# A change to a kernel

A Trainium2 kernel in raw Bass. Each change is traced through the code before it is run; then its result is given, and at the end why.

## The inputs

The reference program's inputs, by name, type and shape:

~~~text
x: float32 [6250, 64]
src: int32 [200000]
dst: int32 [200000]
edge_attr_64: float32 [200000, 64]
edge_weight: float32 [200000]
L0_gnn_weights: float32 [5]
L0_gnn_Wgcn: float32 [64, 64]
L0_gnn_bgcn: float32 [64]
L0_gnn_Wsage_s: float32 [64, 64]
L0_gnn_Wsage_n: float32 [64, 64]
L0_gnn_bsage: float32 [64]
L0_gnn_gin_eps: float32 []
L0_gnn_Wgin: float32 [64, 64]
L0_gnn_bgin: float32 [64]
L0_gnn_Wgc1: float32 [64, 64]
L0_gnn_Wgc2: float32 [64, 64]
L0_gnn_bgc: float32 [64]
L0_gnn_Wedge: float32 [64, 64]
L0_gnn_bedge: float32 [64]
~~~

## The kernel

This version passes the check below. Parts that the changes do not touch are left out, as marked.

~~~python
from contextlib import ExitStack
import concourse.bass as bass
import numpy as np
from concourse import mybir
F32 = mybir.dt.float32
BF16 = mybir.dt.bfloat16
I32 = mybir.dt.int32
U32 = mybir.dt.uint32
ALU = mybir.AluOpType
ACT = mybir.ActivationFunctionType
AX = mybir.AxisListType
P = 128
N, D = 6250, 64
E = 200000
TILES = 8
CHUNK = P * TILES
CHUNKS = -(-E // CHUNK)
LAST_START = E - CHUNK
LAST_OLD = (CHUNKS - 1) * CHUNK - LAST_START
UNROLL = 4
STEPS = CHUNKS // UNROLL
EARLY = 20
LATE = CHUNKS - EARLY
LATE_STEPS = LATE // UNROLL
WINDOW = 48
WINDOWS = -(-N // WINDOW)
NT = -(-N // P)
NPAD = P * NT
# ... lines 29 to 40 stand in the diff
    with ctx:
        def sb(name, shape, dt=F32):
            return ctx.enter_context(nc.sbuf_tensor(name, shape, dt))
        def pb(name, shape):
            return ctx.enter_context(nc.psum_tensor(name, shape, F32))
        def sem(name):
            return ctx.enter_context(nc.semaphore(name))
        table = nc.dram_tensor("node_table", [NPAD, TROW], F32, kind="Internal").ap()
        LOW, HIGH = P, CHUNKS - P
        groups = ((0, P), (1, HIGH))
        sums = sb("sums", [P, 2, SUMS])
# ... lines 52 to 55 left out
        row_w = area[:, 4 * CHUNK:6 * CHUNK].rearrange("p (g e) -> p g e", g=2)
        attr = sb("attr", [P, UNROLL, TILES, D])
        FEATS, HOTS = UNROLL * TILES * BLOCK, UNROLL * TILES * 3 * WINDOW
        ring = sb("ring", [P, FEATS + HOTS])
        feat = ring[:, 0:FEATS].rearrange("p (u j b) -> p u j b", u=UNROLL, b=BLOCK)
# ... lines 61 to 66 stand in the diff
        unfit = sb("unfit", [P, 2])
        unfit_any = sb("unfit_any", [P, 1])
        fits = sb("fits", [P, 1])
        base = sb("base", [P, 2])
        base_row = sb("base_row", [1, CHUNKS], I32)
        passes = sb("passes", [1, 1], I32)
        e_src = sb("e_src", [P, CHUNKS + UNROLL, TILES], U32)
        e_dst = sb("e_dst", [P, CHUNKS, TILES])
        e_win = sb("e_win", [P, CHUNKS, TILES], BF16)
# ... lines 76 to 101 stand in the diff
        inv_count = sb("inv_count", [P, NT])
        table_sb = sb("table_sb", [P, NT, TROW])
        idx = sb("idx", [P, UNROLL, TILES], U32)
        wroot = sb("wroot", [P, UNROLL, TILES])
# ... lines 106 to 109 left out
        sizes = (2 * TILES * D, TILES * D, TILES * 3 * WINDOW, CHUNK, TILES * NT)
        ends = np.cumsum(sizes).tolist()
        early = sb("early", [P, ends[-1]])
        feat_e, attr_e, hot_e, high_e, low_e = (early[:, b - n:b] for b, n in zip(ends, sizes))
# ... lines 114 to 120 stand in the diff
        eps_sb = sb("eps_sb", [P, 1])
        eps_ln = sb("eps_ln", [P, 1])
        gin_scale = sb("gin_scale", [P, 1])
        W_node = sb("W_node", [D + 1, D])
        W_sum = sb("W_sum", [P, D])
        W_pair = sb("W_pair", [P, 2, D])
        h_node = parts_h[:, :].rearrange("p (t d) -> p t d", d=D)
        h = ring[:, 0:NT * D].rearrange("p (t d) -> p t d", d=D)
        h_tmp = ring[:, NT * D:(NT + 4 * GROUP) * D].rearrange("p (k t d) -> p k t d", k=4, d=D)
        squares = attr_flat[:, 0:2 * GROUP * D].rearrange("p (s t d) -> p s t d", s=2, d=D)
        mean = sb("mean", [P, NT])
# ... lines 132 to 146 stand in the diff
        dve_chain, pass_step = sem("dve_chain"), sem("pass_step")
        pool_chain = sem("pool_chain")
        unfit_ready, unfit_counted = sem("unfit_ready"), sem("unfit_counted")
# ... lines 150 to 159 stand in the diff
        node_product, node_taken = sem("node_product"), sem("node_taken")
        staged = sem("staged")
        gathered = [sem(f"gathered{u}") for u in range(UNROLL)]
        attr_loaded = [sem(f"attr_loaded{u}") for u in range(UNROLL)]
        hot_made, wroot_ready, hots_ready = sem("hot_made"), sem("wroot_ready"), sem("hots_ready")
        summed_in = sem("summed_in")
        relu_ready = sem("relu_ready")
        chunk_product = sem("chunk_product")
        early_idx_loaded, early_gathered = sem("early_idx_loaded"), sem("early_gathered")
        src_all_loaded, attr_e_loaded = sem("src_all_loaded"), sem("attr_e_loaded")
        distance_ready, high_ready = sem("distance_ready"), sem("high_ready")
        roots_product, early_chain, early_copied = sem("roots_product"), sem("early_chain"), sem("early_copied")
        early_summed, early_hots_ready = sem("early_summed"), sem("early_hots_ready")
        early_relu_ready, early_product, early_added = sem("early_relu_ready"), sem("early_product"), sem("early_added")
        added = sem("added")
        weights_mixed = sem("weights_mixed")
        out_product, out_taken = sem("out_product"), sem("out_taken")
        centred, squared, var_ready, root_ready = sem("centred"), sem("squared"), sem("var_ready"), sem("root_ready")
        out_ready, stored = sem("out_ready"), sem("stored")
# ... lines 179 to 187 stand in the diff
            return flip_ps[(q - 1) % 2].rearrange("p (j c) -> p j c", j=4)[:, :, 0:n]
        def first_windows(eng, c, n):
            return nc.values_load_multi_w_load_instructions(
                base_row[0:1, bass.ds(c, n)], engines=(eng.engine,), min_val=0, max_val=N - 1,
                skip_runtime_bounds_check_because="destinations are nodes")[1]
        def window_at(first, v):
            return nc.s_assert_within(first + v * WINDOW, 0, NPAD,
                                      skip_runtime_bounds_check_because="first is 0 in all passes but the first")
# ... lines 196 to 205 left out
        ROWS_LOADED = 4 * 16
        def node_rows(t, rows):
# ... lines 208 to 210 left out
            rest = N - full * NT
            return ((v[0:cut], rows[0:cut]), (v[cut:full], rows[cut:full]),
                    (t[full * NT:N, :].rearrange("(p t) d -> p t d", p=1), rows[full:full + 1, 0:rest]))
        X_LOADED = 3 * 16
        @block.sync
        def _(sp):
            sp.dma_start(early_idx.bitcast(I32), src[0:EARLY * CHUNK].rearrange(
                "(c p j) -> p c j", p=P, j=TILES)).then_inc(early_idx_loaded, 16)
            load_rows(sp, dst, raw_dst, dst_loaded)
            load_rows(sp, src, raw_src, src_loaded)
# ... lines 221 to 232 stand in the diff
            sp.wait_ge(base_stored, 1)
            n_pass = sp.value_load(passes[0:1, 0:1], min_val=1, max_val=WINDOWS)
            with sp.Fori(0, n_pass) as v:
                def load_attributes(i, u):
                    start = (i * UNROLL + u + EARLY) * CHUNK
                    if u == UNROLL - 1:
                        start = nc.s_assert_within(
                            start - (i // (LATE_STEPS - 1)) * ((CHUNKS - 1) * CHUNK - LAST_START), min_val=0,
                            max_val=LAST_START, skip_runtime_bounds_check_because="the last chunk is moved back")
                    sp.wait_ge(relu_ready, v * LATE + i * UNROLL + u + 1)
                    sp.dma_start(attr[:, u, :, :].rearrange("p j d -> p (j d)"),
                                 edge_attr[bass.ds(start, CHUNK), :].rearrange(
                                     "(p j) d -> p (j d)", p=P)).then_inc(attr_loaded[u], 16)
                with sp.Fori(0, EARLY) as i:
# ... lines 247 to 253 stand in the diff
                            sp.wait_ge(early_relu_ready, v * EARLY + i + 1)
                            sp.dma_start(attr_e.rearrange("p j d -> p (j d)"),
                                         edge_attr[bass.ds(i * CHUNK, CHUNK), :].rearrange(
                                             "(p j) d -> p (j d)", p=P)).then_inc(attr_e_loaded, 16)
# ... lines 258 to 260 left out
            full, rest = N // NT, N % NT
# ... lines 262 to 275 left out
        def _(pool):
            nc.gpsimd.memset(ident[:], 0.0).then_inc(pool_chain, 1)
            nc.gpsimd.memset(row_far[:], 0.0).then_inc(pool_chain, 1)
            nc.gpsimd.memset(ones[:], 1.0).then_inc(consts, 1)
            pool.wait_ge(pool_chain, 2)
            nc.gpsimd.affine_select(out=ident[:], in_=ident[:], compare_op=ALU.not_equal, fill=1.0, base=0,
                                    pattern=[[-1, P]], channel_multiplier=1).then_inc(consts, 1)
            nc.gpsimd.affine_select(out=row_far[:, 0:LAST_OLD], in_=row_far[:, 0:LAST_OLD], compare_op=ALU.not_equal,
                                    fill=FAR, base=-(HIGH - 1), pattern=[[0, LAST_OLD]],
# ... lines 285 to 292 stand in the diff
                    nc.gpsimd.indirect_dma_start(
                        out=early_x[:, c, j], out_offset=None, in_=x,
                        in_offset=bass.IndirectOffsetOnAxis(ap=early_idx[:, c, j:j + 1], axis=0),
                    ).then_inc(early_gathered, 16)
                if c == 0:
                    nc.gpsimd.iota(root_part[:, NT:NT + 1], [[0, 1]], base=0, channel_multiplier=1,
                                   allow_small_or_imprecise_dtypes=True).then_inc(consts, 1)
                    nc.gpsimd.iota(minus_mid[:], [[0, 1]], base=-(NT // 2), channel_multiplier=-NT,
                                   allow_small_or_imprecise_dtypes=True).then_inc(consts, 1)
                    nc.gpsimd.memset(table_sb[:, :, D:TROW], 0.0).then_inc(pad_x, 1)
# ... lines 303 to 306 left out
            n_pass = pool.value_load(passes[0:1, 0:1], min_val=1, max_val=WINDOWS)
# ... lines 308 to 320 left out
        def _(act):
            load_rows(act, edge_weight, row_w, w_loaded)
            for k, W in enumerate((Wgcn, Wsage_s, Wsage_n, Wgin, Wgc1, Wgc2, Wedge)):
                for half in range(2):
                    act.dma_start(W_in[half * D:(half + 1) * D, k, :], W).then_inc(small_loaded, 16)
            for k, b in enumerate((bgcn, bsage, bgin, bgc, bedge)):
# ... lines 327 to 332 stand in the diff
                    act.wait_ge(src_loaded, ROWS_LOADED)
                    for g, n in groups:
                        nc.scalar.copy(row_src[0:n, g], raw_src[0:n, g]).then_inc(rows_ready, 1)
                for g, n in groups:
                    for half in range(TILES // 4):
# ... lines 338 to 391 stand in the diff
                            act.wait_ge(early_summed, v * EARLY + i + 1)
                            nc.scalar.activation(feat_e[:, :, 0:D], attr_e, ACT.Relu).then_inc(early_relu_ready, 1)
                with act.Fori(0, EARLY) as i:
                    act.wait_ge(src_all_loaded, (v * EARLY + i + 1) * 16)
                    nc.scalar.activation(high_e, src_all, ACT.Square, bias=minus_mid[:]).then_inc(distance_ready, 1)
                    act.wait_ge(early_product, v * EARLY + i + 1)
                    nc.scalar.copy(feat_e[:, :, D:2 * D], early_x[:, i]).then_inc(early_copied, 1)
# ... lines 399 to 404 stand in the diff
                    nc.scalar.activation(squares[:, g % 2], h[:, g * GROUP:(g + 1) * GROUP], ACT.Square).then_inc(squared, 1)
                if g > 0:
                    tiles = slice((g - 1) * GROUP, g * GROUP)
                    act.wait_ge(var_ready, g)
                    nc.scalar.activation(deg_root[:, tiles], var[:, tiles], ACT.Sqrt, bias=eps_ln[:], scale=1.0 / D
                                         ).then_inc(root_ready, 1)
        @block.vector
        def _(dve):
            chain = [0]
            def link(ins):
# ... lines 415 to 427 stand in the diff
            for g, n in groups:
                nc.vector.tensor_reduce(out=least[0:n, g:g + 1], in_=raw_dst[0:n, g], axis=AX.X, op=ALU.min)
                last = nc.vector.tensor_reduce(out=most[0:n, g:g + 1], in_=raw_dst[0:n, g], axis=AX.X, op=ALU.max)
            link(last)
            link(nc.vector.tensor_tensor(out=unfit[:], in0=most[:], in1=least[:], op=ALU.subtract))
            link(nc.vector.tensor_scalar(unfit[:], unfit[:], WINDOW - 0.5, None, ALU.is_gt))
            nc.vector.tensor_reduce(out=unfit_any[:], in_=unfit[:], axis=AX.X, op=ALU.max).then_inc(unfit_ready, 1)
# ... lines 435 to 440 left out
            nc.vector.scalar_tensor_tensor(out=row_dst[0:HIGH, 1], in0=raw_dst[0:HIGH, 1], scalar=base[0:HIGH, 1:2],
                                           in1=row_far[0:HIGH], op0=ALU.subtract, op1=ALU.add).then_inc(base_ready, 1)
            dve.wait_ge(base_flipped, 1)
            nc.vector.tensor_copy(base_row[:], misc_ps[0:1, P:P + CHUNKS]).then_inc(base_stored, 1)
            q = 0
            for g, n in groups:
                for half in range(TILES // 4):
                    q += 1
# ... lines 449 to 502 stand in the diff
            lo, hi = slice(0, D), slice(D, P)
            def scaled(to, of, by):
                return nc.vector.tensor_scalar(to, of, by, None, ALU.mult)
# ... lines 506 to 517 left out
            plus(W_node[lo], W_in[lo, GC1], mix_sb[lo, 3:4])
            link(plus(W_node[D:D + 1], b_in[D:D + 1, 2], mix_sb[D:D + 1, 2:3]))
            nc.vector.tensor_tensor(out=W_node[lo], in0=W_node[lo], in1=ident[lo, 0:D], op=ALU.add)
# ... lines 521 to 536 stand in the diff
            nc.vector.tensor_copy(table_sb[:, :, D:D + 1], inv_root[:, :].unsqueeze(2)).then_inc(table_ready, 1)
            dve.wait_ge(sums_zeroed, 2)
# ... lines 539 to 545 stand in the diff
                        c = i * UNROLL + u + EARLY
                        it = v * LATE + i * UNROLL + u
                        turn = v * LATE_STEPS + i + 1
# ... lines 549 to 552 left out
                        dve.wait_ge(gathered[u], turn * (16 * TILES))
                        nc.vector.tensor_tensor(out=wroot[:, u], in0=e_w[:, c], in1=feat[:, u, :, 2 * D],
                                                op=ALU.mult).then_inc(wroot_ready, 1)
# ... lines 556 to 560 left out
                    def add(u):
# ... lines 562 to 577 left out
                    if early:
                        first, = first_windows(dve, i, 1)
# ... lines 580 to 582 left out
                def add_sums(acc, first, done):
                    to = bass.ds(window_at(first, v), WINDOW)
# ... lines 585 to 599 left out
                    def then(ins):
                        steps[0] += 1
                        ins.then_inc(early_chain, 1)
                        dve.wait_ge(early_chain, count + steps[0])
# ... lines 604 to 627 left out
            def combine(g):
                tiles, s = slice(g * GROUP, (g + 1) * GROUP), g % 2
# ... lines 630 to 642 left out
            def scale(g):
                tiles = slice(g * GROUP, (g + 1) * GROUP)
# ... lines 645 to 647 left out
            for g in range(GROUPS + 1):
                if g < GROUPS:
                    combine(g)
                if g > 0:
                    tiles = slice((g - 1) * GROUP, g * GROUP)
                    dve.wait_ge(squared, g)
                    nc.vector.tensor_reduce(out=var[:, tiles], in_=squares[:, (g - 1) % 2], axis=AX.X, op=ALU.add).then_inc(var_ready, 1)
                if g > 1:
                    scale(g - 2)
            scale(GROUPS - 1)
        @block.tensor
        def _(pe):
# ... lines 660 to 666 stand in the diff
            for g, n in groups:
                last = nc.tensor.transpose(misc_ps[0:1, P + g * P:P + g * P + n], base[0:n, g:g + 1], ident[0:n, 0:n])
            last.then_inc(base_flipped, 1)
            q = 0
            for k, rows in enumerate((row_dst, row_w, row_src)):
                if k == 1:
                    pe.wait_ge(w_loaded, ROWS_LOADED)
                for g, n in groups:
# ... lines 675 to 677 left out
                    for half in range(TILES // 4):
# ... lines 679 to 681 left out
                        elif q > DST_FLIPS + 2:
                            pe.wait_ge(flip_used, q - 2 - DST_FLIPS)
                        for j in range(4):
                            last = nc.tensor.transpose(flip_ps[(q - 1) % 2][:, j * P:j * P + n],
                                                       v[0:n, 4 * half + j], ident[0:n, 0:n])
# ... lines 687 to 729 stand in the diff
                        last = nc.tensor.matmul(to[:, 0:3 * WINDOW], features[:, j, 0:2 * D],
                                                hots[:, j].rearrange("p k n -> p (k n)"),
# ... lines 732 to 737 stand in the diff
                            last = nc.tensor.matmul(root_ps[:, j * (NT + 1):(j + 1) * (NT + 1)],
                                                    high_e[:, j:CHUNK:TILES], root_part[:, :], start=True, stop=True)
                        last.then_inc(roots_product, 1)
                    for u in range(UNROLL):
# ... lines 742 to 745 left out
                        segment_sums(acc_ps[u % 2], feat[:, u], hot[:, u]).then_inc(chunk_product, 1)
                        if early and u == 1:
                            pe.wait_ge(early_relu_ready, v * EARLY + i + 2)
                            pe.wait_ge(early_hots_ready, v * EARLY + i + 1)
                            pe.wait_ge(early_added, (v * EARLY + i + 1) * 3)
                            segment_sums(acc_e, feat_e, hot_e).then_inc(early_product, 1)
                with pe.Fori(0, EARLY) as i:
                    late_step(i, True)
                with pe.Fori(EARLY, LATE_STEPS) as i:
# ... lines 755 to 761 stand in the diff
                for k, to, W in ((0, sum_ps[g % 2], W_sum[:, :]), (1, pair_ps[g % 2], W_pair[:, :, :].rearrange("p a d -> p (a d)"))):
                    for n in range(GROUP):
                        t = g * GROUP + n
                        last = nc.tensor.matmul(to[:, n], sums[:, k, t:t + (P - 1) * NT + 1:NT], W, start=True, stop=True)
                last.then_inc(out_product, 1)
# ... lines 767 to 783 left out
~~~

## The check

Each version is built for the chip and then run in the instruction-level simulator with its race detector on. The run must end, and the outputs must be finite and agree with the reference within bounds. A version can fail by a data race, a semaphore race, a deadlock, NaN or inf, wrong values, a read of memory that it has not written, or a refusal by the build. The simulator fills memory that was never written with NaN and refuses most reads of bytes that still belong to an earlier tile. The race detector takes semaphore waits and drains, with what follows from them, as order. Queue order serves between TensorE's matmuls and transposes, except in the row-tile case below; on another engine it does not order a compute instruction's write after an earlier compute instruction's read, whatever the distance. It also counts as data races, when nothing orders them, two engines on one PSUM bank and 32-partition quadrant, reads included; two matmuls from different row tiles of one tiling mode into one bank and quadrant; and two Pool instructions in which different Q7 cores both read or both write the same 16 partitions, the cores being counted from each operand's start partition. A wait on an engine's compute instruction covers its earlier compute instructions. Most reads of SBUF or PSUM bytes last written under another tensor's name are refused, padding included.

## Change 1, to the kernel above

~~~diff
--- before.py
+++ after.py
@@ -29,12 +29,13 @@
 SUMS = NPAD + WINDOW
 TROW = D + 4
 BLOCK = D + TROW
-DEG_CHUNKS = 2
-DEG_SLOTS = 4
+BITS = WINDOW.bit_length()
+SHIFTED = NT + NT
+PAD = 1 << (BITS - 1)
 FAR = 1.0e6
 EPS = 1e-5
 GROUP = 7
-assert CHUNKS == STEPS * UNROLL and EARLY % UNROLL == 0 and EARLY <= LATE_STEPS and NT >= WINDOW and NT % GROUP == 0 and UNROLL == 2 * DEG_CHUNKS
+assert CHUNKS == STEPS * UNROLL and EARLY % UNROLL == 0 and EARLY <= LATE_STEPS and NT >= WINDOW and NT % GROUP == 0 and 2 * PAD > WINDOW
 def build(nc, x, src, dst, edge_attr, edge_weight, mix, Wgcn, bgcn, Wsage_s, Wsage_n, bsage,
           gin_eps, Wgin, bgin, Wgc1, Wgc2, bgc, Wedge, bedge, out):
     ctx = ExitStack()
@@ -61,6 +62,8 @@
         hot = ring[:, FEATS:FEATS + HOTS].rearrange("p (u j k n) -> p u j k n", u=UNROLL, k=3, n=WINDOW)
         attr_flat = attr[:, :, :, :].rearrange("p u j b -> p (u j b)")
         row_far = ring[:, SUMS + 12 * D:SUMS + 12 * D + CHUNK]
+        kept = ring[:, 0:CHUNK]
+        signs = ring[:, CHUNK:2 * CHUNK]
         row_dst = attr_flat[:, 0:2 * CHUNK].rearrange("p (g e) -> p g e", g=2)
         least = sb("least", [P, 2])
         most = sb("most", [P, 2])
@@ -76,26 +79,32 @@
         scratch = sb("scratch", [P, CHUNKS * TILES])
         e_tmp = scratch[:, :].rearrange("p (c j) -> p c j", j=TILES)
         e_w = sb("e_w", [P, CHUNKS, TILES])
-        assert NT * D * 2 == CHUNKS * TILES * 4
         parts_h = sb("parts_h", [P, NT * D])
-        w_parts = parts_h[:, :].bitcast(BF16).rearrange("p (c j k) -> p c j k", j=TILES, k=4)
         ident = sb("ident", [P, P])
         ones = sb("ones", [P, P])
         iota_b = sb("iota_b", [P, NT], BF16)
         minus_mid = sb("minus_mid", [P, 1])
         at = SUMS + 12 * D + CHUNK
-        iota_t = ring[:, at:at + WINDOW * DEG_CHUNKS * TILES // 2].bitcast(BF16).rearrange("p (n j) -> p n j", n=WINDOW)
-        at += WINDOW * DEG_CHUNKS * TILES // 2
         assert FEATS <= SUMS and at + EARLY * TILES <= FEATS + HOTS
         early_idx = ring[:, at:at + EARLY * TILES].bitcast(U32).rearrange("p (c j) -> p c j", j=TILES)
         win_off = sb("win_off", [P, 1])
         zero = sb("zero", [P, 1])
-        w_stage = sb("w_stage", [P, DEG_SLOTS, DEG_CHUNKS, TILES, 4], BF16)
-        hot_b = scratch[:, :].bitcast(BF16)[:, 0:DEG_SLOTS * WINDOW * DEG_CHUNKS * TILES].rearrange(
-            "p (s n j) -> p s n j", s=DEG_SLOTS, n=WINDOW)
-        deg_sum = ring[:, 0:SUMS]
-        deg_node = scratch[:, 0:2 * 4 * NT].rearrange("p (k t) -> p k t", t=NT)
-        deg_max = sb("deg_max", [P, NT, 2])
+        at = 2 * CHUNK
+        def piece(n):
+            nonlocal at
+            at += n
+            return ring[:, at - n:at]
+        slots, cuts, row_starts = piece(WINDOW), piece(WINDOW + 1), piece(P + 2)
+        at_least = piece(2 * (P + 2)).rearrange("p (g n) -> p g n", g=2)
+        row_hot = piece(2 * (P + 2)).rearrange("p (g n) -> p g n", g=2)
+        signed = piece(2 * (WINDOW + 1)).rearrange("p (g n) -> p g n", g=2)
+        at_node, row_no, rest, bit, bit_off = piece(2), piece(2), piece(2), piece(2 * BITS), piece(2 * BITS)
+        bit, bit_off = (t.rearrange("p (k g) -> p k g", g=2) for t in (bit, bit_off))
+        window_deg = piece(2 * 2 * 2 * (PAD + SHIFTED)).rearrange("p (s g k n) -> p s g k n", s=2, g=2, k=2)
+        unmoved = piece(2 * 2 * SHIFTED).rearrange("p (g k n) -> p g k n", g=2, k=2)
+        assert at <= SUMS
+        deg_node = scratch[:, 0:2 * NT].rearrange("p (k t) -> p k t", t=NT)
+        deg_max = sb("deg_max", [P, 2, NT])
         deg_root = sb("deg_root", [P, NT])
         root_part = sb("root_part", [P, NT + 1])
         inv_root = root_part[:, 0:NT]
@@ -114,7 +123,7 @@
         feat_e, attr_e, low_e = (t.rearrange("p (j n) -> p j n", j=TILES) for t in (feat_e, attr_e, low_e))
         hot_e = hot_e.rearrange("p (j k n) -> p j k n", j=TILES, k=3)
         src_all = high_e.bitcast(I32)
-        xT = early[0:D + 1, 0:2 * GROUP * P].rearrange("p (s c) -> p s c", s=2)
+        xT = sb("xT", [D + 1, P])
         W_in = ring[:, SUMS:SUMS + 7 * D].rearrange("p (k d) -> p k d", d=D)
         b_in = ring[0:D + 1, SUMS + 7 * D:SUMS + 12 * D].rearrange("p (k d) -> p k d", d=D)
         mix_sb = sb("mix_sb", [P, 5])
@@ -132,15 +141,16 @@
         var = sb("var", [P, NT])
         psum = pb("psum", [P, 8 * 512])
         bank = [psum[:, k * 512:(k + 1) * 512] for k in range(8)]
-        acc_ps, flip_ps, misc_ps, node_ps, deg_ps = bank[0:2], bank[2:4], bank[4], bank[5:7], bank[0:2] + bank[5:7]
+        acc_ps, flip_ps, misc_ps, x_ps, node_ps = bank[0:2], bank[2:4], bank[4], bank[2][0:D, 0:P], bank[3][:, 0:D]
         acc_e, root_ps = bank[7], bank[4]
-        x_ps = [psum[0:D, s * 1024:s * 1024 + GROUP * P] for s in range(2)]
+        w_ps = psum[:, 0:1024], psum[:, 5 * 512:7 * 512]
+        deg_ps = bank[7][:, 0:2 * NT].rearrange("p (k t) -> p k t", t=NT)
         sum_ps = [psum[:, s * 2048:s * 2048 + GROUP * D].rearrange("p (t c) -> p t c", c=D) for s in range(2)]
         pair_ps = [psum[:, s * 2048 + 512:s * 2048 + 512 + GROUP * 2 * D].rearrange("p (t c) -> p t c", c=2 * D)
                    for s in range(2)]
         dst_loaded, src_loaded, w_loaded = sem("dst_loaded"), sem("src_loaded"), sem("w_loaded")
         far_ready, pad_x, pair_zeroed, sums_zeroed = sem("far_ready"), sem("pad_x"), sem("pair_zeroed"), sem("sums_zeroed")
-        ones_part, deg_zeroed, zero_ready = sem("ones_part"), sem("deg_zeroed"), sem("zero_ready")
+        zero_ready = sem("zero_ready")
         x_loaded, small_loaded = sem("x_loaded"), sem("small_loaded")
         consts = sem("consts")
         gathers_begun, windows_set = sem("gathers_begun"), sem("windows_set")
@@ -150,10 +160,10 @@
         base_ready, base_flipped, base_stored = sem("base_ready"), sem("base_flipped"), sem("base_stored")
         rows_ready, flipped, flip_used = sem("rows_ready"), sem("flipped"), sem("flip_used")
         dst_flip_used = sem("dst_flip_used")
-        w_high, w_split = sem("w_high"), sem("w_split")
-        w_staged, src_wrapped = sem("w_staged"), sem("src_wrapped")
-        deg_summed, deg_turned = sem("deg_summed"), sem("deg_turned")
-        hot_b_ready, deg_product, deg_added = sem("hot_b_ready"), sem("deg_product"), sem("deg_added")
+        src_wrapped, w_lifted = sem("src_wrapped"), sem("w_lifted")
+        cuts_set, signs_summed = sem("cuts_set"), sem("signs_summed")
+        deg_chain, windows_moved = sem("deg_chain"), sem("windows_moved")
+        deg_product, deg_added = sem("deg_product"), sem("deg_added")
         root_in, root_out = sem("root_in"), sem("root_out")
         table_ready, table_stored = sem("table_ready"), sem("table_stored")
         x_flipped, x_flip_used, ones_row = sem("x_flipped"), sem("x_flip_used"), sem("ones_row")
@@ -179,9 +189,10 @@
         FLIPS = 3 * 2 * (TILES // 4)
         DST_FLIPS = FLIPS // 3
         GROUPS = NT // GROUP
+        ALONE = NT - LATE_STEPS
+        def node_tile(i):
+            return ALONE + i
         block = ctx.enter_context(nc.Block())
-        flat_w, flat_tmp = e_w[:, :, :].rearrange("p c j -> p (c j)"), scratch[:, :]
-        parts = w_parts[:, :, :, :].rearrange("p c j k -> p (c j) k")
         def flip_place(t, g, n, half):
             return t[:, g * P:g * P + n, 4 * half:4 * half + 4].rearrange("p c j -> p j c")
         def flip_of(q, n):
@@ -221,12 +232,6 @@
             sp.wait_ge(pad_x, 2)
             for of, to in node_rows(x, table_sb[:, :, 0:D]):
                 sp.dma_start(to, of).then_inc(x_loaded, 16)
-            sp.wait_ge(deg_summed, 1)
-            for k in range(DEG_CHUNKS):
-                for part in range(4):
-                    row = 32 * k + part
-                    sp.dma_start(deg_node[:, 4 * k + part, :],
-                                 deg_sum[row:row + 1, 0:NPAD].rearrange("k (p t) -> k p t", t=NT)).then_inc(deg_turned, 16)
             sp.wait_ge(table_ready, 1)
             sp.dma_start(table.rearrange("(p t) d -> p (t d)", p=P),
                          table_sb[:, :, :].rearrange("p t d -> p (t d)")).then_inc(table_stored, 16)
@@ -247,7 +252,6 @@
                     for u in range(UNROLL):
                         load_attributes(i, u)
                         if u == 1:
-                            sp.wait_ge(node_taken, GROUPS)
                             sp.wait_ge(roots_product, v * EARLY + i + 1)
                             sp.dma_start(src_all, src[bass.ds(i * CHUNK, CHUNK)].rearrange("(a e) -> a e", a=1)
                                          .to_broadcast([P, CHUNK])).then_inc(src_all_loaded, 16)
@@ -285,8 +289,9 @@
                                     channel_multiplier=1).then_inc(far_ready, 1)
             nc.gpsimd.iota(iota_b[:], [[1, NT]], base=0, channel_multiplier=0,
                            allow_small_or_imprecise_dtypes=True).then_inc(consts, 1)
-            nc.gpsimd.iota(iota_t[:], [[1, WINDOW], [0, DEG_CHUNKS * TILES]], base=0, channel_multiplier=0,
-                           allow_small_or_imprecise_dtypes=True).then_inc(consts, 1)
+            for t, step, n in ((slots, 1, WINDOW), (cuts, 1, WINDOW + 1), (row_starts, NT, P + 2)):
+                nc.gpsimd.iota(t, [[step, n]], base=0, channel_multiplier=0,
+                               allow_small_or_imprecise_dtypes=True).then_inc(consts, 1)
             pool.wait_ge(early_idx_loaded, 16)
             for c in range(EARLY):
                 for j in range(TILES):
@@ -327,6 +332,9 @@
                 act.dma_start(b_in[D:D + 1, k, :], b.rearrange("(a d) -> a d", a=1)).then_inc(small_loaded, 16)
             act.dma_start(mix_sb[:, :], mix.rearrange("(a k) -> a k", a=1).to_broadcast([P, 5])).then_inc(small_loaded, 16)
             act.dma_start(eps_sb[:, :], gin_eps.to_broadcast([P, 1])).then_inc(small_loaded, 16)
+            act.wait_ge(w_loaded, ROWS_LOADED)
+            for g, n in groups:
+                nc.scalar.copy(w_ps[g][0:n], row_w[0:n, g]).then_inc(w_lifted, 1)
             q = DST_FLIPS
             for to in (e_w, e_src):
                 if to is e_src:
@@ -338,54 +346,47 @@
                         q += 1
                         act.wait_ge(flipped, q)
                         nc.scalar.copy(flip_place(to, g, n, half), flip_of(q, n)).then_inc(flip_used, 1)
-                if to is e_w:
-                    act.wait_ge(flip_used, q - DST_FLIPS)
-                    nc.scalar.copy(parts[:, :, 0], flat_w).then_inc(w_high, 1)
             act.wait_ge(flip_used, FLIPS - DST_FLIPS)
             nc.scalar.copy(idx[:, :, :], e_src[:, EARLY:EARLY + UNROLL]).then_inc(staged, UNROLL)
             nc.scalar.copy(e_src[:, CHUNKS:CHUNKS + UNROLL], e_src[:, EARLY:EARLY + UNROLL]).then_inc(src_wrapped, 1)
             act.wait_ge(src_wrapped, 1)
+            for t in range(ALONE):
+                act.wait_ge(x_flipped, t + 1)
+                if t == 0:
+                    act.wait_ge(ones_row, 1)
+                nc.scalar.copy(xT[0:D], x_ps).then_inc(x_flip_used, 1)
+                act.wait_ge(node_product, t + 1)
+                nc.scalar.copy(h_node[:, t], node_ps).then_inc(node_taken, 1)
             act.wait_ge(base_stored, 1)
             n_pass = act.value_load(passes[0:1, 0:1], min_val=1, max_val=WINDOWS)
-            act.wait_ge(w_split, 1)
-            act.wait_ge(ones_part, 1)
             with act.Fori(0, n_pass) as v:
-                act.wait_ge(deg_product, v * 2 * STEPS + DEG_SLOTS)
-                def stage_weights(i, half):
-                    for s in range(2):
-                        act.wait_ge(deg_product, v * 2 * STEPS + i * 2 + s + 1)
-                        nc.scalar.copy(w_stage[:, 2 * half + s],
-                                       w_parts[:, bass.ds(i * UNROLL + s * DEG_CHUNKS, DEG_CHUNKS)]).then_inc(w_staged, 1)
-                with act.Fori(0, STEPS // 2) as i2:
-                    stage_weights(i2 * 2, 0)
-                    stage_weights(i2 * 2 + 1, 1)
-                stage_weights(STEPS - 1, 0)
+                act.wait_ge(cuts_set, v + 1)
+                for n in range(WINDOW + 1):
+                    for g, rows in groups:
+                        last = nc.scalar.activation(signs[0:rows], row_dst[0:rows, g], ACT.Sign, bias=cuts[0:rows, n:n + 1],
+                                                    scale=-1.0, accum_out=signed[0:rows, g, n:n + 1])
+                last.then_inc(signs_summed, 1)
             act.wait_ge(zero_ready, 1)
-            for k in range(2):
-                nc.scalar.copy(sums[:, k], zero[:, 0:1].to_broadcast([P, SUMS])).then_inc(sums_zeroed, 1)
+            nc.scalar.copy(sums[:, 0], zero[:, 0:1].to_broadcast([P, SUMS])).then_inc(sums_zeroed, 1)
             act.wait_ge(root_in, 1)
-            nc.scalar.activation(deg_root[:], deg_max[:, :, 0], ACT.Sqrt).then_inc(root_out, 1)
-            for g in range(GROUPS + 1):
-                if g < GROUPS:
-                    act.wait_ge(x_flipped, g + 1)
-                    if g == 0:
-                        act.wait_ge(ones_row, 1)
-                    nc.scalar.copy(xT[0:D, g % 2], x_ps[g % 2]).then_inc(x_flip_used, 1)
-                if g > 0:
-                    act.wait_ge(node_product, g)
-                    nc.scalar.copy(h_node[:, (g - 1) * GROUP:g * GROUP],
-                                   node_ps[(g - 1) % 2][:, 0:GROUP * D].rearrange("p (t d) -> p t d", d=D)
-                                   ).then_inc(node_taken, 1)
+            nc.scalar.activation(deg_root[:], deg_max[:, 0], ACT.Sqrt).then_inc(root_out, 1)
             act.sem_inc(relu_ready, UNROLL)
             act.sem_inc(early_relu_ready, 1)
-            act.wait_ge(consts, 6)
-            act.wait_ge(node_taken, GROUPS)
+            act.wait_ge(consts, 8)
             act.wait_ge(early_gathered, EARLY * TILES * 16)
             with act.Fori(0, n_pass) as v:
                 def late_step(i, early):
                     for u in range(UNROLL):
                         act.wait_ge(gathered[u], (v * LATE_STEPS + i + 1) * (16 * TILES))
                         nc.scalar.copy(idx[:, u], e_src[:, (i + 1) * UNROLL + u + EARLY]).then_inc(staged, 1)
+                        if u == 0:
+                            step = v * LATE_STEPS + i + ALONE
+                            act.wait_ge(node_product, step)
+                            was = nc.s_assert_within(node_tile(i - 1) + (LATE_STEPS - 1 - i) // (LATE_STEPS - 1) * LATE_STEPS, ALONE,
+                                                     NT - 1, skip_runtime_bounds_check_because="the tile before, or the last one")
+                            nc.scalar.copy(h_node[:, bass.ds(was, 1)].rearrange("p t d -> p (t d)"), node_ps).then_inc(node_taken, 1)
+                            act.wait_ge(x_flipped, step + 1)
+                            nc.scalar.copy(xT[0:D], x_ps).then_inc(x_flip_used, 1)
                         act.wait_ge(summed_in, v * LATE + i * UNROLL + u + 1)
                         nc.scalar.activation(feat[:, u, :, 0:D], attr[:, u], ACT.Relu).then_inc(relu_ready, 1)
                         if early and u == 1:
@@ -399,6 +400,8 @@
                     late_step(i, True)
                 with act.Fori(EARLY, LATE_STEPS) as i:
                     late_step(i, False)
+            act.wait_ge(node_product, n_pass * LATE_STEPS + ALONE)
+            nc.scalar.copy(h_node[:, NT - 1], node_ps).then_inc(node_taken, 1)
             for g in range(GROUPS + 1):
                 if g < GROUPS:
                     act.wait_ge(centred, g + 1)
@@ -415,13 +418,14 @@
                 chain[0] += 1
                 ins.then_inc(dve_chain, 1)
                 dve.wait_ge(dve_chain, chain[0])
-            dve.sem_inc(deg_added, DEG_SLOTS * DEG_CHUNKS)
             dve.sem_inc(added, 2 * 3)
             dve.sem_inc(early_added, 3)
             nc.vector.memset(zero[:], 0.0).then_inc(zero_ready, 1)
-            nc.vector.memset(w_parts[:, :, :, 3:4], 1.0).then_inc(ones_part, 1)
-            nc.vector.memset(deg_sum[:], 0.0).then_inc(deg_zeroed, 1)
+            nc.vector.memset(sums[:, 1], 0.0).then_inc(sums_zeroed, 1)
             nc.vector.memset(eps_ln[:], EPS)
+            nc.vector.memset(xT[D:D + 1], 1.0).then_inc(ones_row, 1)
+            nc.vector.memset(deg_node, 0.0)
+            nc.vector.memset(row_hot, 0.0)
             nc.vector.memset(least[:], 0.0)
             link(nc.vector.memset(most[:], 0.0))
             dve.wait_ge(dst_loaded, ROWS_LOADED)
@@ -449,54 +453,6 @@
                     dve.wait_ge(flipped, q)
                     nc.vector.tensor_copy(flip_place(e_dst, g, n, half), flip_of(q, n)).then_inc(dst_flip_used, 1)
             dve.wait_ge(dst_flip_used, DST_FLIPS)
-            dve.wait_ge(w_high, 1)
-            link(nc.vector.tensor_tensor(out=flat_tmp, in0=flat_w, in1=parts[:, :, 0], op=ALU.subtract))
-            link(nc.vector.tensor_copy(parts[:, :, 1], flat_tmp))
-            nc.vector.tensor_tensor(out=parts[:, :, 2], in0=flat_tmp, in1=parts[:, :, 1], op=ALU.subtract).then_inc(w_split, 1)
-            dve.wait_ge(w_split, 1)
-            n_pass = dve.value_load(passes[0:1, 0:1], min_val=1, max_val=WINDOWS)
-            def window(v, count):
-                nc.vector.tensor_scalar(e_tmp[:], e_dst[:], win_off[:, 0:1], -1.0, ALU.subtract, ALU.max).then_inc(pass_step, 1)
-                dve.wait_ge(pass_step, count + v * 3 + 1)
-                nc.vector.tensor_scalar(e_win[:], e_tmp[:], float(WINDOW), None, ALU.min).then_inc(pass_step, 1)
-                nc.vector.tensor_scalar(win_off[:], win_off[:], float(WINDOW), None, ALU.add).then_inc(pass_step, 1)
-                dve.wait_ge(pass_step, count + v * 3 + 3)
-                dve.sem_inc(windows_set, 1)
-            dve.wait_ge(consts, 4)
-            link(nc.vector.memset(win_off[:], 0.0))
-            dve.wait_ge(deg_zeroed, 1)
-            with dve.Fori(0, n_pass) as v:
-                window(v, 0)
-                def one_hots(i, half):
-                    before = dve.snap(v * 2 * STEPS + i * 2)
-                    for s in range(2):
-                        slot = 2 * half + s
-                        dve.wait_ge(deg_product, before + (s + 1))
-                        tiles = e_win[:, bass.ds(i * UNROLL + s * DEG_CHUNKS, DEG_CHUNKS)].rearrange("p c j -> p (c j)")
-                        nc.vector.tensor_tensor(
-                            out=hot_b[:, slot], in0=tiles.unsqueeze(1).to_broadcast([P, WINDOW, DEG_CHUNKS * TILES]),
-                            in1=iota_t[:, :, :], op=ALU.is_equal).then_inc(hot_b_ready, 1)
-                def add_degrees(i, half):
-                    firsts = first_windows(dve, i * UNROLL, UNROLL)
-                    for s in range(2):
-                        slot = 2 * half + s
-                        dve.wait_ge(deg_product, v * 2 * STEPS + i * 2 + (s + 1 + DEG_SLOTS))
-                        dve.wait_ge(deg_added, v * CHUNKS + i * UNROLL + (s + DEG_SLOTS) * DEG_CHUNKS)
-                        for k in range(DEG_CHUNKS):
-                            u = s * DEG_CHUNKS + k
-                            to = deg_sum[32 * k:32 * k + 4, bass.ds(window_at(firsts[u], v), WINDOW)]
-                            nc.vector.tensor_tensor(out=to, in0=to, in1=deg_ps[slot][32 * k:32 * k + 4, 0:WINDOW],
-                                                    op=ALU.add).then_inc(deg_added, 1)
-                one_hots(0, 0)
-                with dve.Fori(0, STEPS // 2) as i2:
-                    one_hots(i2 * 2 + 1, 1)
-                    add_degrees(i2 * 2, 0)
-                    one_hots(i2 * 2 + 2, 0)
-                    add_degrees(i2 * 2 + 1, 1)
-                add_degrees(STEPS - 1, 0)
-            dve.wait_ge(deg_added, n_pass * CHUNKS + DEG_SLOTS * DEG_CHUNKS)
-            dve.sem_inc(deg_summed, 1)
-            nc.vector.memset(xT[D:D + 1], 1.0).then_inc(ones_row, 1)
             dve.wait_ge(small_loaded, 16 * 21)
             dve.wait_ge(pair_zeroed, 1)
             GCN, SAGE_S, SAGE_N, GIN, GC1, GC2, EDGE = range(7)
@@ -521,16 +477,71 @@
             link(plus(W_node[D:D + 1], b_in[D:D + 1, 3], mix_sb[D:D + 1, 3:4]))
             link(plus(W_node[D:D + 1], b_in[D:D + 1, 4], mix_sb[D:D + 1, 4:5]))
             dve.sem_inc(weights_mixed, 1)
-            dve.wait_ge(deg_turned, 16 * 8)
-            high, mid, low, count = (deg_node[:, k::4, :] for k in range(4))
-            for to, of in ((high, mid), (high, low)):
-                link(nc.vector.tensor_tensor(out=to, in0=to, in1=of, op=ALU.add))
-            for k, of in enumerate((deg_node[:, 0::4], deg_node[:, 3::4])):
-                last = nc.vector.tensor_tensor(out=deg_max[:, :, k], in0=of[:, 0], in1=of[:, 1], op=ALU.add)
-            link(last)
-            nc.vector.tensor_scalar(deg_max[:], deg_max[:], 1.0, None, ALU.max).then_inc(root_in, 1)
+            n_pass = dve.value_load(passes[0:1, 0:1], min_val=1, max_val=WINDOWS)
+            def window(v, count):
+                nc.vector.tensor_scalar(e_tmp[:], e_dst[:], win_off[:, 0:1], -1.0, ALU.subtract, ALU.max).then_inc(pass_step, 1)
+                dve.wait_ge(pass_step, count + v * 3 + 1)
+                nc.vector.tensor_scalar(e_win[:], e_tmp[:], float(WINDOW), None, ALU.min).then_inc(pass_step, 1)
+                nc.vector.tensor_scalar(win_off[:], win_off[:], float(WINDOW), None, ALU.add).then_inc(pass_step, 1)
+                dve.wait_ge(pass_step, count + v * 3 + 3)
+                dve.sem_inc(windows_set, 1)
+            dve.wait_ge(consts, 6)
+            nc.vector.tensor_copy(at_node, base[:])
+            link(nc.vector.tensor_scalar(cuts, cuts, -0.5, None, ALU.add))
+            dve.wait_ge(w_lifted, 2)
+            DEG_LINKS = 6 + 4 * BITS
+            with dve.Fori(0, n_pass) as v:
+                before = dve.snap(v * DEG_LINKS)
+                links = [0]
+                def then(ins):
+                    links[0] += 1
+                    ins.then_inc(deg_chain, 1)
+                    dve.wait_ge(deg_chain, before + links[0])
+                dve.sem_inc(cuts_set, 1)
+                nc.vector.memset(window_deg, 0.0)
+                for g in range(2):
+                    last = nc.vector.tensor_scalar(at_least[:, g], row_starts, at_node[:, g:g + 1], None, ALU.is_le)
+                then(last)
+                nc.vector.tensor_tensor(out=row_hot[:, :, 1:], in0=at_least[:, :, 0:P + 1], in1=at_least[:, :, 1:], op=ALU.subtract)
+                then(nc.vector.tensor_reduce(out=row_no, in_=at_least, axis=AX.X, op=ALU.add))
+                then(nc.vector.tensor_scalar(row_no, row_no, -float(NT), float(NT), ALU.mult, ALU.add))
+                then(nc.vector.tensor_tensor(out=rest, in0=row_no, in1=at_node, op=ALU.add))
+                for k in reversed(range(BITS)):
+                    then(nc.vector.tensor_scalar(bit[:, k], rest, float(1 << k), None, ALU.is_ge))
+                    then(nc.vector.scalar_tensor_tensor(out=rest, in0=bit[:, k], scalar=-float(1 << k), in1=rest,
+                                                        op0=ALU.mult, op1=ALU.add))
+                then(nc.vector.tensor_scalar(bit_off, bit, -1.0, 1.0, ALU.mult, ALU.add))
+                for n in range(WINDOW):
+                    for g, rows in groups:
+                        last = nc.vector.scalar_tensor_tensor(
+                            out=kept[0:rows], in0=row_dst[0:rows, g], scalar=slots[0:rows, n:n + 1], in1=w_ps[g][0:rows],
+                            op0=ALU.is_equal, op1=ALU.mult, accum_out=window_deg[0:rows, 0, g, 0, PAD + n:PAD + n + 1])
+                dve.wait_ge(signs_summed, v + 1)
+                for g, rows in groups:
+                    last = nc.vector.tensor_tensor(out=window_deg[0:rows, 0, g, 1, PAD:PAD + WINDOW], in0=signed[0:rows, g, 1:],
+                                                   in1=signed[0:rows, g, 0:WINDOW], op=ALU.subtract)
+                then(last)
+                for turn, k in enumerate(reversed(range(BITS))):
+                    of, to = window_deg[:, turn % 2], window_deg[:, 1 - turn % 2]
+                    for g, rows in groups:
+                        last = nc.vector.tensor_scalar(unmoved[0:rows, g], of[0:rows, g, :, PAD:], bit_off[0:rows, k, g:g + 1], None, ALU.mult)
+                    then(last)
+                    for g, rows in groups:
+                        last = nc.vector.scalar_tensor_tensor(
+                            out=to[0:rows, g, :, PAD:], in0=of[0:rows, g, :, PAD - (1 << k):PAD - (1 << k) + SHIFTED],
+                            scalar=bit[0:rows, k, g:g + 1], in1=unmoved[0:rows, g], op0=ALU.mult, op1=ALU.add)
+                    if k:
+                        then(last)
+                last.then_inc(windows_moved, 1)
+                dve.wait_ge(deg_product, v + 1)
+                for t in (at_node, slots, cuts):
+                    nc.vector.tensor_scalar(t, t, float(WINDOW), None, ALU.add)
+                then(nc.vector.tensor_tensor(out=deg_node, in0=deg_node, in1=deg_ps, op=ALU.add))
+                assert links[0] == DEG_LINKS and BITS % 2 == 0
+            nc.vector.tensor_scalar(deg_max[:, 0], deg_node[:, 0], 1.0, None, ALU.max)
+            nc.vector.tensor_scalar(deg_max[:, 1], deg_node[:, 1], 0.5, 1.0, ALU.mult, ALU.max).then_inc(root_in, 1)
             dve.wait_ge(root_in, 1)
-            link(nc.vector.reciprocal(inv_count[:], deg_max[:, :, 1]))
+            link(nc.vector.reciprocal(inv_count[:], deg_max[:, 1]))
             dve.wait_ge(root_out, 1)
             link(nc.vector.reciprocal(inv_root[:], deg_root[:]))
             dve.wait_ge(x_loaded, X_LOADED)
@@ -539,7 +550,7 @@
             dve.wait_ge(early_gathered, EARLY * TILES * 16)
             link(nc.vector.memset(win_off[:], 0.0))
             with dve.Fori(0, n_pass) as v:
-                window(v, n_pass * 3)
+                window(v, 0)
                 def late_step(i, early):
                     firsts = first_windows(dve, EARLY + i * UNROLL, UNROLL)
                     def features(u):
@@ -660,7 +671,7 @@
             pe.sem_inc(chunk_product, UNROLL)
             pe.sem_inc(roots_product, 1)
             pe.sem_inc(early_product, 1)
-            pe.wait_ge(consts, 4)
+            pe.wait_ge(consts, 6)
             pe.wait_ge(unfit_ready, 1)
             nc.tensor.matmul(misc_ps[:, 0:1], ones[:], unfit_any[:], start=True, stop=True).then_inc(unfit_counted, 1)
             pe.wait_ge(base_ready, 1)
@@ -687,43 +698,27 @@
                         last.then_inc(flipped, 1)
             pe.wait_ge(base_stored, 1)
             n_pass = pe.value_load(passes[0:1, 0:1], min_val=1, max_val=WINDOWS)
-            pe.sem_inc(deg_product, DEG_SLOTS)
+            pe.wait_ge(x_loaded, X_LOADED)
+            pe.wait_ge(weights_mixed, 1)
+            pe.wait_ge(flip_used, FLIPS - DST_FLIPS)
+            def flip_x(t):
+                nc.tensor.transpose(x_ps, table_sb[:, t, 0:D], ident[:]).then_inc(x_flipped, 1)
+            def node_part():
+                nc.tensor.matmul(node_ps, xT[:, :], W_node[:, :], start=True, stop=True).then_inc(node_product, 1)
+            for t in range(ALONE):
+                flip_x(t)
+                pe.wait_ge(x_flip_used, t + 1)
+                node_part()
+                pe.wait_ge(node_taken, t + 1)
+            flip_x(ALONE)
             with pe.Fori(0, n_pass) as v:
-                def sum_degrees(i, half):
-                    for s in range(2):
-                        slot, step = 2 * half + s, v * 2 * STEPS + i * 2 + s
-                        pe.wait_ge(hot_b_ready, step + 1)
-                        pe.wait_ge(w_staged, step + 1)
-                        pe.wait_ge(deg_added, (step + 1) * DEG_CHUNKS)
-                        for k in range(DEG_CHUNKS):
-                            for j in range(TILES):
-                                last = nc.tensor.matmul(deg_ps[slot][32 * k:32 * k + 4, 0:WINDOW], w_stage[:, slot, k, j],
-                                                        hot_b[:, slot, :, k * TILES + j], start=(j == 0), stop=(j == TILES - 1))
-                        last.then_inc(deg_product, 1)
-                with pe.Fori(0, STEPS // 2) as i2:
-                    sum_degrees(i2 * 2, 0)
-                    sum_degrees(i2 * 2 + 1, 1)
-                sum_degrees(STEPS - 1, 0)
-            pe.wait_ge(deg_summed, 1)
-            pe.wait_ge(x_loaded, X_LOADED)
-            pe.wait_ge(flip_used, FLIPS - DST_FLIPS)
-            for g in range(GROUPS + 1):
-                if g < GROUPS:
-                    if g >= 2:
-                        pe.wait_ge(x_flip_used, g - 1)
-                    for n in range(GROUP):
-                        last = nc.tensor.transpose(x_ps[g % 2][:, n * P:(n + 1) * P], table_sb[:, g * GROUP + n, 0:D], ident[:])
-                    last.then_inc(x_flipped, 1)
-                if g == 1:
-                    pe.wait_ge(weights_mixed, 1)
-                if g > 0:
-                    pe.wait_ge(x_flip_used, g)
-                    if g > 2:
-                        pe.wait_ge(node_taken, g - 2)
-                    for n in range(GROUP):
-                        last = nc.tensor.matmul(node_ps[(g - 1) % 2][:, n * D:(n + 1) * D],
-                                                xT[:, (g - 1) % 2, n * P:(n + 1) * P], W_node[:, :], start=True, stop=True)
-                    last.then_inc(node_product, 1)
+                pe.wait_ge(windows_moved, v + 1)
+                for g, rows in groups:
+                    for part in range(2):
+                        last = nc.tensor.matmul(deg_ps, row_hot[0:rows, g, 1 - part:1 - part + P],
+                                                window_deg[0:rows, 0, g, :, PAD + part * NT:PAD + (part + 1) * NT],
+                                                start=(g, part) == (0, 0), stop=(g, part) == (1, 1))
+                last.then_inc(deg_product, 1)
             with pe.Fori(0, n_pass) as v:
                 def segment_sums(to, features, hots):
                     for j in range(TILES):
@@ -732,6 +727,12 @@
                                                 start=(j == 0), stop=(j == TILES - 1))
                     return last
                 def late_step(i, early):
+                    step = v * LATE_STEPS + i + ALONE
+                    pe.wait_ge(x_flip_used, step + 1)
+                    pe.wait_ge(node_taken, step + 1)
+                    node_part()
+                    flip_x(nc.s_assert_within(node_tile(i + 1) - i // (LATE_STEPS - 1) * LATE_STEPS, ALONE, NT - 1,
+                                              skip_runtime_bounds_check_because="the next tile, or the first one"))
                     if early:
                         pe.wait_ge(high_ready, v * EARLY + i + 1)
                         for j in range(TILES):
@@ -755,7 +756,7 @@
                     late_step(i, False)
             pe.wait_ge(early_added, (n_pass * EARLY + 1) * 3)
             pe.wait_ge(added, (n_pass * LATE + 2) * 3)
-            pe.wait_ge(node_taken, GROUPS)
+            pe.wait_ge(node_taken, n_pass * LATE_STEPS + ALONE + 1)
             for g in range(GROUPS):
                 if g >= 2:
                     pe.wait_ge(out_taken, g - 1)
~~~

### Trace

1. The diff in order.
 - Constants: BITS=6, SHIFTED=98, PAD=32; the DEG_* constants go.
 - Views: `kept` and `signs` are laid in `ring`.
 - The bf16 `w_parts`, `w_stage` and `hot_b` go, and so does `deg_sum`. About a dozen pieces of `ring` from column 2048 come in, and `deg_node` shrinks.
 - `xT` leaves `early` for its own tensor.
 - PSUM: `x_ps` is bank 2, `node_ps` bank 3, `w_ps` banks 0,1 and 5,6, `deg_ps` bank 7.
 - Semaphores are exchanged.
 - SP loses the degree turn and a `node_taken` wait. Pool's `consts` goes from 6 to 8.
 - ACT gets the weight lift, five node tiles alone, the Sign loop, and one tile per late step.
 - DVE gets an in-row degree computation and zeroes `sums[:, 1]`. PE follows suit.

2. Space. From 2048: slots 2096, cuts 2145, row_starts 2275, at_least 2535, row_hot 2795, signed 2893, small pieces 2923, window_deg 3963, unmoved 4355. That is below SUMS=6320, so W_in (6320), row_far (7088) and early_idx (8112) stay clear. `xT` adds 512 B a partition and `w_stage` frees 4*2*8*4*2 = 512 B, so the total does not move.

3. Are the `consts` counts right? ones 1, ident 2, iota_b 3, slots/cuts/row_starts 4 to 6, the two column iotas 7 and 8. DVE and PE wait for 6 and ACT for 8: consistent.

4. Degree algebra. `at_least[n]` is 49n <= at_node, so its sum is row+1 and `rest` = at_node - 49*row, at most 48. `row_hot[1+r]` is hot for row r. Part 0 uses columns 1:129, part 1 columns 0:128, which lands on row r+1. Slots 0..47 shifted by at most 48 end at column 95, below 98. The largest move reads from PAD-32 = 0, and the PAD zeros come from the memset in both halves. Six turns end in half 0, which PE reads. For at_node above 6321, `row_hot` is all zero and the values stay finite.

5. Counts. sign(cut_n - dst) summed, differenced between n+1 and n, gives twice the count; `deg_max[:, 1]` multiplies by 0.5. FAR entries cancel there and never equal a slot. `row_dst` is relative to the chunk's base, and `slots`, `cuts` and `at_node` all advance by 48 per pass.

6. DEG_LINKS. Four links, 12 in the bit loop, bit_off makes 17, the count 18, six `unmoved` 24, five moves 29, `deg_node` 30. 6+4*6 = 30, so `before` is exact in every pass. The k=0 move carries `windows_moved` instead.

7. Could a write overtake a read on DVE? Turn 1 writes `unmoved` and half 0 after `then(last)` of turn 0 has waited. The bit loop waits after each instruction. `slots` advances after the products, in place, and the final `then` covers all three before the next pass. The memset of `window_deg` in the next pass follows `deg_product`. The `then` after `at_least` covers that memset before any accumulator lands. `kept` and `signs` are only overwritten, never read, so no write follows a read there.

8. ACT and DVE in the Sign loop. Pass 0: `cuts_set` 1 follows `link` on cuts. `signs_summed` sits on the last of 98 activations, and the wait covers the earlier ones. DVE advances `cuts` only after it, and the next `cuts_set` comes after the final `then`. No open side.

9. PSUM of the degrees. ACT writes `w_ps` into banks 0,1,5,6 while PE flips in 2,3 and uses misc bank 4. DVE waits `w_lifted` 2, and in1 is the only PSUM tensor of that instruction, as the Trainium skill's PSUM page requires. `deg_ps` is one accumulation group of four matmuls in bank 7, start on the first only. K of 128 and 68 both begin at partition 0. PE's next pass waits for `windows_moved`, which follows DVE's read. acc_e reuses bank 7 only after `early_hots_ready`, with DVE past the degrees. The waits before the acc_ps sums (lines 742-745) are left out, but those sums need gathers from the table, which follows `table_ready`.

10. Does the node pipeline block? Alone, t=0: x_flipped 1, x_flip_used 1, node_product 1, node_taken 1; after t=4 all are 5, then flip 6. Late i=0: ACT waits node_product 5, copies to tile 4+43//43*44 = 48 (junk for now), node_taken 6; x_flipped 6 holds, x_flip_used 6. PE waits for 6 and 6, makes product 6 (tile 5), flips tile 6. Middle i=20: ACT step 25, was = 24, PE makes tile 25. Last i=43: PE makes tile 48 and flips 49-44 = 5 for another pass. After one pass product is 49, ACT copies tile 48, node_taken is 50 = 44+5+1, PE's final wait. With two passes, i=0 of the second stores a true tile 48.

11. Hazards there. ACT rewrites `xT` only after node_product of the preceding tile. PE rewrites bank 2 after x_flip_used and bank 3 after node_taken. While PE writes one of those banks ACT reads the other. The ones row reaches PE through ACT's `ones_row` wait. PE enters once `flip_used` is 8, so ACT has finished with banks 2 and 3.

12. Cycle over engines? ACT's alone tiles need `weights_mixed`, which DVE issues before its degree loop and without a wait on ACT's node work. `w_lifted` comes earlier on ACT. In late steps ACT i needs gathers whose slots PE freed in step i-1. No circle appears.

13. Removed waits. `node_taken` before `src_all` guarded `xT` inside `early`, which no longer lies there. `w_high` had ordered e_w for DVE; now `sums_zeroed` 2 includes ACT's increment, issued after the e_w copies. `row_dst` lies under attr: the load waits `relu_ready`, given by ACT after `root_in`, after all readers. x columns of `table_sb` are not rewritten; DVE writes only column D.

14. `sums[:, 1]` is now zeroed early. Does `area` reach it? The definition of `area` is left out. The shown `row_w` ends at 6*CHUNK = 6144, below 6320, so even if it views `sums` that part stays in half 0. Where `row_src` lies is not printed.

15. `windows_set` now counts n_pass instead of twice that. No printed line waits on it. `pass_step` was rebased with `window(v, 0)`. base beyond row 68 is read by `at_node`; its writer is left out.

16. Operands: `LATE_STEPS - 1 - i` subtracts a loop value from a constant and divides by 43, close to the existing `i // (LATE_STEPS - 1)`. Sign with a [P,1] bias and accumulator fits the activation form. The accumulator of `scalar_tensor_tensor` is taken as a sum; the Trainium skill does not say.

17. Weighing: no printed line yields a fault. The riskiest new access is `node_ps`/`xT` shared between PE and ACT across the loop, closed by `pe.wait_ge(node_taken, step + 1)` and `act.wait_ge(node_product, step)`. What remains open is hidden: lines behind `windows_set`, `area` and base. The forecast is that the version passes.

Verdict before the run: it passes the check (chance of passing: 72 in 100).

### Result

The version was refused by the build.

~~~text
AssertionError: a register-held lhsT / LDWEIGHTS address is not supported with float32 operands
  line 669, in build: @block.tensor
  line 754, in _: late_step(i, True)
  line 734, in late_step: flip_x(nc.s_assert_within(node_tile(i + 1) - i // (LATE_STEPS - 1) * LATE_STEPS, ALONE, NT - 1,
  line 705, in flip_x: nc.tensor.transpose(x_ps, table_sb[:, t, 0:D], ident[:]).then_inc(x_flipped, 1)
~~~

## Trying a fix

The build refuses a stationary operand (`lhsT`) in float32 whose address sits in a register. In a transpose the data is that operand. `flip_x` passes `table_sb[:, t, 0:D]`: the calls with `range(ALONE)` and `ALONE` have fixed addresses, but the call the change added to `late_step` derives `t` from the loop variable `i`. No other printed TensorE operand does so. A repair can put each next tile at a fixed address before PE flips it. ACT can read it through a register, as it does with `e_src`, and already meets PE once per step. `deg_max` gives 98 columns where 64 are needed, and its last printed reads precede `table_ready`. After `x_flipped` reaches `step + 1` the previous tile has been read, and `x_flip_used` on the following copy also covers the staging.

~~~diff
--- before.py
+++ after.py
@@ -106,4 +106,5 @@
         deg_node = scratch[:, 0:2 * NT].rearrange("p (k t) -> p k t", t=NT)
         deg_max = sb("deg_max", [P, 2, NT])
+        x_stage = deg_max[:, :, :].rearrange("p k t -> p (k t)")[:, 0:D]
         deg_root = sb("deg_root", [P, NT])
         root_part = sb("root_part", [P, NT + 1])
@@ -374,4 +375,5 @@
             act.sem_inc(early_relu_ready, 1)
             act.wait_ge(consts, 8)
+            act.wait_ge(table_ready, 1)
             act.wait_ge(early_gathered, EARLY * TILES * 16)
             with act.Fori(0, n_pass) as v:
@@ -387,4 +389,7 @@
                             nc.scalar.copy(h_node[:, bass.ds(was, 1)].rearrange("p t d -> p (t d)"), node_ps).then_inc(node_taken, 1)
                             act.wait_ge(x_flipped, step + 1)
+                            following = nc.s_assert_within(node_tile(i + 1) - i // (LATE_STEPS - 1) * LATE_STEPS, ALONE, NT - 1,
+                                                           skip_runtime_bounds_check_because="the next tile, or the first one")
+                            nc.scalar.copy(x_stage, table_sb[:, following, 0:D])
                             nc.scalar.copy(xT[0:D], x_ps).then_inc(x_flip_used, 1)
                         act.wait_ge(summed_in, v * LATE + i * UNROLL + u + 1)
@@ -732,6 +737,5 @@
                     pe.wait_ge(node_taken, step + 1)
                     node_part()
-                    flip_x(nc.s_assert_within(node_tile(i + 1) - i // (LATE_STEPS - 1) * LATE_STEPS, ALONE, NT - 1,
-                                              skip_runtime_bounds_check_because="the next tile, or the first one"))
+                    nc.tensor.transpose(x_ps, x_stage, ident[:]).then_inc(x_flipped, 1)
                     if early:
                         pe.wait_ge(high_ready, v * EARLY + i + 1)
~~~

Every stationary address on PE is now fixed, all counts stay as they were, and no SBUF is added. ACT's wait for `table_ready` puts the first staging write after both readers of `deg_max`; PE's wait for `x_flip_used` precedes each flip, and a pass of 44 steps wraps to tile 5 as before. The remaining risk is a second fault behind the refusal, likely the early memset of `sums[:, 1]` or the new degree loop, neither yet simulated. Chance of passing: 64 in 100.

The patched version failed with a data race.

~~~text
RaceCondition: Single-core race (core 0)
WRITE(ring) without proper synchronization with prior op WRITE(ring) which is DVE instruction #63, but this WRITE is only synchronized with DVE instructions through #62.
Prior Instruction I-1556 : DVE TensorScalarPtr wait:S[deg_chain]>=R[DVE_tmp_1553] out=[dt.float32@ring_set:[[8832, 128], [1, 1024]], dt.float32@ring_set+2955:[[8832, 128], [1, 1]]] in=[dt.float32@attr_set:[[2048, 128], [1, 1024]], dt.float32@ring_set+2048:[[8832, 128], [1, 1]], dt.float32@psum_set:[[4096, 128], [1, 1024]]] op0=AluOpType.is_equal reverse0=False op1=AluOpType.mult reverse1=False apply_transpose=False is_tensor_scalar_addr=False is_scalar_tensor_tensor=True is_tensor_tensor_scan=False negate_second_output=False 
[cut]
~~~

### A second try, on top of the first

The run shows the refusal gone; a fault it hid appears. The prior write is the product with n = 0, g = 0: its accumulator column 2955 is 2923 + PAD, the start of `window_deg` plus 32, and its main output is `kept`, columns 0 to 1023 of `ring`. The rest of the message is cut; the other write, ordered through DVE instruction 62 but not 63, is likely the g = 1 product into the same `kept`. Step 7 cleared `kept` because nothing reads it, but two writes on DVE need order as well. All 96 products repeat this, and ACT's 98 `Sign` activations do the same to `signs`. A repair can wait between writes: `then` on each product, with 2 * WINDOW more in DEG_LINKS, and an increment and wait per activation on `signs_summed`. The next pass is already ordered through `cuts_set`.

~~~diff
--- before.py
+++ after.py
@@ -365,7 +365,7 @@
                 for n in range(WINDOW + 1):
                     for g, rows in groups:
-                        last = nc.scalar.activation(signs[0:rows], row_dst[0:rows, g], ACT.Sign, bias=cuts[0:rows, n:n + 1],
-                                                    scale=-1.0, accum_out=signed[0:rows, g, n:n + 1])
-                last.then_inc(signs_summed, 1)
+                        nc.scalar.activation(signs[0:rows], row_dst[0:rows, g], ACT.Sign, bias=cuts[0:rows, n:n + 1],
+                                             scale=-1.0, accum_out=signed[0:rows, g, n:n + 1]).then_inc(signs_summed, 1)
+                        act.wait_ge(signs_summed, v * (2 * (WINDOW + 1)) + (2 * n + g + 1))
             act.wait_ge(zero_ready, 1)
             nc.scalar.copy(sums[:, 0], zero[:, 0:1].to_broadcast([P, SUMS])).then_inc(sums_zeroed, 1)
@@ -495,5 +495,5 @@
             link(nc.vector.tensor_scalar(cuts, cuts, -0.5, None, ALU.add))
             dve.wait_ge(w_lifted, 2)
-            DEG_LINKS = 6 + 4 * BITS
+            DEG_LINKS = 6 + 4 * BITS + 2 * WINDOW
             with dve.Fori(0, n_pass) as v:
                 before = dve.snap(v * DEG_LINKS)
@@ -519,8 +519,8 @@
                 for n in range(WINDOW):
                     for g, rows in groups:
-                        last = nc.vector.scalar_tensor_tensor(
+                        then(nc.vector.scalar_tensor_tensor(
                             out=kept[0:rows], in0=row_dst[0:rows, g], scalar=slots[0:rows, n:n + 1], in1=w_ps[g][0:rows],
-                            op0=ALU.is_equal, op1=ALU.mult, accum_out=window_deg[0:rows, 0, g, 0, PAD + n:PAD + n + 1])
-                dve.wait_ge(signs_summed, v + 1)
+                            op0=ALU.is_equal, op1=ALU.mult, accum_out=window_deg[0:rows, 0, g, 0, PAD + n:PAD + n + 1]))
+                dve.wait_ge(signs_summed, (v + 1) * (2 * (WINDOW + 1)))
                 for g, rows in groups:
                     last = nc.vector.tensor_tensor(out=window_deg[0:rows, 0, g, 1, PAD:PAD + WINDOW], in0=signed[0:rows, g, 1:],
~~~

Each write of `kept` and `signs` now follows a wait on the one before. DEG_LINKS becomes 30 + 96 = 126, which the assertion checks, and DVE waits for 98 activations per pass, so the last is still covered; no increment of a later pass can come before that wait. No memory is added. The remaining risk lies in what has not been simulated yet: the accumulated values, the moved windows and the staged tiles in the late loop. Chance of passing: 66 in 100.

The patched version passed the check.

The run confirms that the version with both patches builds and passes the check; it was not run on a chip. The second patch adds the order that the race detector asked for. The message was cut before it named the later write; that this is the g = 1 product is inferred from the code. No printed line reads `kept` or `signs`, so the order of their writes sets no value that the kernel uses. No run tested the `signs` waits alone. "PE's wait for `x_flip_used` precedes each flip" is too wide: it holds for flips in `late_step`, while the first flip outside it has no such wait.

## Why change 1 failed

The rule for the refusal comes from the message: a float32 stationary operand needs a fixed address. That a transpose's data takes that role follows from the Trainium skill's TensorE page. Before the change, Python loops gave every flip such an address.

The second rule is the race detector's: queue order on DVE does not order a write after an earlier write to the same bytes, even when nothing reads them. Before the change neither `kept` nor `signs` existed.

On a chip. The build refuses this version, so no program exists and nothing reaches a chip.

The trace in hindsight. Step 16 missed the refusal. It checked `LATE_STEPS - 1 - i`, the Sign activation and one accumulator, but never put the new loop value in `flip_x` against the operand it addresses. Steps 10 and 11 counted the semaphores of that transpose and the reuse of `xT` and banks 2 and 3, and took the instruction itself to be buildable.

Step 7 missed the race. For `kept` and `signs` it asked only whether a write could overtake a read; that `kept` is never read does not order its writes against each other. Step 8's "No open side" has the same gap for `signs`: it ordered ACT against DVE, not the activations among themselves.

Step 17's sentence that no printed line yields a fault is false, and it ranked an access shared by two engines above both faults. The counts that decide steps 2, 6 and 10 hold for the version traced: 4355 columns, 30 links, `node_taken` 50 after one pass. The patched version has 126 links.

To carry over. When a TensorE transpose or matmul moves from an unrolled Python loop into a `Fori`, check which operand the loop value addresses: this builder refuses a register-held lhsT of float32, and a transpose's input is lhsT. Check an output that nothing reads as well: on DVE, the check wants repeated writes to the same bytes ordered by a wait, a drain or what follows from them.
